# A change to a kernel

A Trainium2 kernel in raw Bass. Each change is traced through the code before it is run; then its result is given, and at the end why.

## The inputs

From the reference program:

~~~python
kernel_name = 'mk_macaron_d2_jaxref_r8_c91a48'
~~~

The reference program's inputs, by name, type and shape:

~~~text
L0_attn_x: float32 [2, 1024, 256]
L0_attn_w_qkv: float32 [6144, 256]
L0_attn_w_out: float32 [256, 2048]
L0_ffn_w_gate_up: float32 [2048, 256]
L0_ffn_w_proj: float32 [256, 1024]
L1_attn_W_Q: float32 [256, 256]
L1_attn_W_K: float32 [256, 256]
L1_attn_W_V: float32 [256, 256]
L1_ffn_gate_w: float32 [8, 256]
L1_ffn_gate_b: float32 [8]
L1_ffn_W1: float32 [8, 128, 256]
L1_ffn_W2: float32 [8, 256, 128]
L1_ffn_W3: float32 [8, 128, 256]
L1_ffn_Ws1: float32 [128, 256]
L1_ffn_Ws2: float32 [256, 128]
L1_ffn_Ws3: float32 [128, 256]
~~~

## The kernel

This version passes the check below. Parts that the changes do not touch are left out, as marked.

~~~python
import math
from collections import namedtuple
import numpy as np
import concourse.bass as bass
from concourse import mybir
from concourse.alu_op_type import AluOpType as ALU
B, S, D = 2, 1024, 256
P = 128
TT = S // P
DC = D // P
HALF = 512
NHALF = S // HALF
TPH = HALF // P
HEADS, HD = 16, 128
PAIRS = HEADS // 2
FF = 4 * D
FT = FF // P
# ... lines 18 to 23 left out
RMS_EPS = float(np.finfo(np.float32).eps)
SM_SCALE = 1.0 / math.sqrt(HD)
def shape_tables():
# ... lines 27 to 33 left out
    half = D // 2
# ... lines 35 to 39 left out
    down = (f(1.0) / scale).astype(f)
# ... lines 41 to 49 left out
class Signal:
    def __init__(self, sem, stages, per_pair, per_head, first):
        self.sem, self.stages, self.per_pair, self.per_head, self.first = sem, stages, per_pair, per_head, first
# ... lines 53 to 59 left out
    def before(self, b, stage):
        return sum(B * count for count, _ in self.stages[:stage]) + b * self.stages[stage][0]
    def in_pair(self, p, i):
        return self.first + p * self.per_pair + i
    def in_head(self, n, i):
        return n * self.per_head + i
def build_program(nc, x, w_qkv, w_out, w_gu, w_proj, W_Q, W_K, W_V, gate_w, gate_b, W1, W2, W3, Ws1, Ws2, Ws3,
                  t_rope, t_xpos, t_decay, t_small, t_ident, t_ones, out):
    f32, f32r, bf16, fp16 = mybir.dt.float32, mybir.dt.float32r, mybir.dt.bfloat16, mybir.dt.float16
# ... lines 69 to 72 left out
    place = {"at": base}
    size_of = {f32: 4, f32r: 4, bf16: 2, fp16: 2}
    def sb(name, shape, dt):
        n = size_of[dt]
        for s in shape[1:]:
            n *= s
        t = nc.alloc_sbuf_tensor_at(name, list(shape), dt, offset=place["at"])
        place["at"] += -(-n // 32) * 32
        return t
# ... lines 82 to 127 left out
    ones = small[:, 0:1]
# ... lines 129 to 149 left out
    q_thr = sb("q_thr", [P, NG], f32)
    top_setup = place["at"]
# ... lines 152 to 157 stand in the diff
    sq_sum = sb("sq_sum", [P, NHALF, 2, HALF], f32)
    ms4 = sb("ms4", [P, TT], f32)
    inv05 = sb("inv05", [P, TT], f32)
    top_ffn = place["at"]
    place["at"] = phase0
    lgT = sb("lgT", [NE, S], f32)
# ... lines 164 to 195 left out
    top_ret = place["at"]
    place["at"] = wffn_at
    at_lo = sb("at_lo", [P, TT, HALF], f32r)
    assert place["at"] <= wffn_at + 16384
    place["at"] = top_setup
    w_all = [sb("w_all0", [P, HEADS, D], f32)]
    place["at"] = max(place["at"], top_moe)
# ... lines 203 to 217 stand in the diff
    oT_hi = sb("oT_hi", [P, 2, D], f32r)
    oT_lo = sb("oT_lo", [P, 2, D], f32r)
# ... lines 220 to 225 stand in the diff
    nbias = sb("nbias", [P, 16], f32)
    rsum = sb("rsum", [P, 16], f32)
# ... lines 228 to 230 left out
    rope = sb("rope", [P, 2, S], f32)
    top_att = place["at"]
# ... lines 233 to 240 left out
    X_STAGES = [(TT, TT), (HEADS * TT, 2 * TT), (TT, TT), (NX * TT, NX * TT), (TT, TT), (NX * TT, NX * TT)]
    LN_X = [FFN_X[0], ATT_X, FFN_X[1], MOE_X[0], RET_X, MOE_X[1]]
    NLN = len(LN_X)
    def x_final(b, l, t):
        if l in (4, NLN):
            return x_added.before(0, l - 1) + TPH * down_no[NX - 1, NHALF * b + t // TPH] + t % TPH + 1
        return x_added.at(b, LN_X[l] - TT + t + 1)
    PHASES = [(b, half) for b in range(B) for half in range(NHALF)]
    NS = len(PHASES) * FT
    AFTER_UP = {2: 0, 3: 1, 5: 2, 7: 3}
# ... lines 251 to 257 stand in the diff
    BLOCKS = SLOTS // 4
    PV_LAG = 7
    P_EXP = 15
    QKO = [2, 3, 0, 1]
    PRE_QKO = [2, 0, 3, 1]
    QK_READY = {0: 3, 4: 4, 8: 7, 12: 8}
    W_ORDER = [1, 0, 2]
    Side = namedtuple("Side", "name d i bank after")
# ... lines 266 to 283 left out
    SIDES = {}
    SIDES["even"] = {**always,
        11: [Side("wo", 0, 0, 7, op7)],
        12: [Side("qk", 1, 3, 6, ("qk", 1, 2)), Side("op", 0, 0, 7, ("wo", 0, 0))]}
    SIDES["odd"] = {**always,
        1: [Side("w", 1, 1, 7, op2)],
        2: [Side("qk", 0, 6, 6, ("qk", 0, 5)), Side(*op3, 7, ("w", 1, 1))],
        7: [Side("w", 1, 0, 7, op5)],
        8: [Side("qk", 1, 1, 6, ("qk", 1, 0)), Side(*op6, 7, ("w", 1, 0))],
# ... lines 293 to 300 stand in the diff
        5: [Side("ln", 1, 1, 7, ("ln", 1, 0))],
        6: [Side("ln", 1, 2, 6, ("qk", 0, 7))],
        7: [Side("v", 0, 2, 7, ("ln", 1, 1))],
        8: [Side("qk", 1, 0, 6, ("ln", 1, 2)), Side("v", 0, 3, 7, ("v", 0, 2))],
        9: [Side("ln", 1, 3, 7, ("v", 0, 3))],
        10: [Side("qk", 1, 1, 6, ("qk", 1, 0)), Side("v", 1, 0, 7, ("ln", 1, 3))],
# ... lines 307 to 339 left out
    with ctx:
        def signal(name, per_b=0, per_pair=0, stages=1, per_head=0, first=0):
            parts = [(per_b // stages, per_b // stages)] * stages if isinstance(per_b, int) else per_b
            return Signal(ctx.enter_context(nc.semaphore(name)), parts, per_pair, per_head, first)
        two_banks = [ctx.enter_context(nc.psum_tensor(f"banks{i}", [P, 2 * HALF], f32)) for i in range(4)]
        bank = [two_banks[i // 2][:, (i % 2) * HALF:(i % 2 + 1) * HALF] for i in range(8)]
# ... lines 346 to 354 left out
        x_added = signal("x_added", X_STAGES, SLOTS, first=B * TT)
# ... lines 356 to 366 left out
        sq_psum, ms_ready, inv_ready = (signal(n, per_head=len(PHASES)) for n in ("sq_psum", "ms_ready", "inv_ready"))
# ... lines 368 to 391 left out
        w_psum, w_hi_done, w_lo_done = (signal(n, per_head=3) for n in ("w_psum", "w_hi_done", "w_lo_done"))
        wo_psum, wo_hi_done, wo_lo_done = (signal(n, per_head=1) for n in ("wo_psum", "wo_hi_done", "wo_lo_done"))
        rope_shift = signal("rope_shift", 0, 2 * 8)
        qk_psum, rope_cos_done, rope_b, rope_sum, qk_hi, qk_lo = (
            signal(n, 0, 8) for n in ("qk_psum", "rope_cos_done", "rope_b", "rope_sum", "qk_hi", "qk_lo"))
        v_psum, v_hi_done, v_lo_done = (signal(n, 0, 4) for n in ("v_psum", "v_hi_done", "v_lo_done"))
# ... lines 398 to 542 left out
        def _(pool):
            def rsqrt_ln(b, l, half):
                pool.wait_ge(ln_var.sem, ln_var.at(b, NHALF * l + half + 1))
                tiles = slice(half * TPH, (half + 1) * TPH)
                nc.gpsimd.tensor_tensor(rstd[:, b, tiles], ve[:, b, tiles], neg_half[:, tiles], ALU.pow).then_inc(ln_rstd.sem, 1)
# ... lines 548 to 550 left out
            def ffn(f, l):
                def lo(s):
                    pool.wait_ge(h_hi_done.sem, h_hi_done.in_head(f, s + 1))
                    at = (slice(None), s // FT % NHALF, s % FT, slice(None))
                    nc.gpsimd.tensor_tensor(hT_lo[at], ff_h[:, s % 3, :], fl(hT_hi[at]), ALU.subtract).then_inc(h_lo_pool.sem, 1)
                def sum_squares(s):
# ... lines 557 to 563 left out
                    nc.gpsimd.tensor_tensor(sq_sum[:, phase % NHALF, ht % 2, :], sq_sum[:, phase % NHALF, (ht - 1) % 2, :], ff_sq[:, s % 2, :],
                                            ALU.add).then_inc(sq_added.sem, 1)
                def rsqrt_rms(phase):
                    pool.wait_ge(ms_ready.sem, ms_ready.in_head(f, phase + 1))
                    tiles = slice(phase % NHALF * TPH, (phase % NHALF + 1) * TPH)
                    nc.gpsimd.tensor_tensor(inv05[:, tiles], ms4[:, tiles], neg_half[:, tiles], ALU.pow).then_inc(inv_ready.sem, 1)
# ... lines 570 to 593 left out
            def rope_lo(j, c):
                r, k = j // 4, QKO[j % 4]
                cols = slice(k % 2 * HALF, (k % 2 + 1) * HALF)
                pool.wait_ge(qk_hi.sem, c(qk_hi, j + 1))
                nc.gpsimd.tensor_tensor(QK_lo[:, r, k // 2, cols], rp_q[:, j % 2, :], QK_hi[:, r, k // 2, cols],
                                        ALU.subtract).then_inc(qk_lo.sem, 1)
            def attention_pair(body, base):
# ... lines 601 to 604 left out
                def probs_lo(z, d):
                    k = ((base + d) * SLOTS + z) % 3
                    pool.wait_ge(ph_done.sem, of(ph_done, z + 1, d))
                    nc.gpsimd.tensor_tensor(Pl[:, z % 4, :], Pm[:, k, :], Ph[:, z % 4, :], ALU.subtract).then_inc(pl_done.sem, 1)
                def sides_of(s):
                    if s >= 0:
                        return [side for side in SIDES[body][s] if side.name == "qk"]
                    if has_before(body):
                        return [side._replace(d=side.d - 1) for side in SIDES[body_of(base - 1)][s + SLOTS] if side.name == "qk"]
                    return []
                for s in range(SLOTS if has_slots(body) else 1):
                    if has_slots(body):
                        for side in sides_of(s - 1):
# ... lines 618 to 631 stand in the diff
            def attention():
                pool.wait_ge(rope_in.sem, 16)
                def pre(sig, i):
                    return sig.in_pair(0, i)
                for j in range(4):
# ... lines 637 to 644 stand in the diff
                    attention_pair("odd" if p % B else "even", p)
                attention_pair("last", NP - 1)
                attention_pair("tail", NP)
            def experts(m, l):
                rsqrt_ln(1, l, 0)
                rsqrt_ln(1, l, 1)
                for i, (e, c) in enumerate(UPS):
                    slot = (m * NX + e) % LAG
                    pool.wait_ge(mo_hi_done.sem, mo_hi_done.in_head(m, i + 1))
                    nc.gpsimd.tensor_tensor(mT_lo[:, slot, c, :], mo_h[:, i % 2, :], mT_hi[:, slot, c, :],
                                            ALU.subtract).then_inc(mo_lo_done.sem, 1)
# ... lines 656 to 658 left out
            def rotation(b, groups):
                for g in groups:
# ... lines 661 to 663 left out
                    nc.gpsimd.tensor_tensor(rot[:, g % 2, 0, :], rot[:, g % 2, 0, :], rot[:, g % 2, 1, :], ALU.subtract).then_inc(r_even.sem, 1)
                    for n, (which, chunk) in enumerate(((2, 1), (0, 0))):
                        pool.wait_ge(r_qhi.sem, r_qhi.at(b, 2 * g + n + 1))
                        nc.gpsimd.tensor_tensor(rq_lo[:, m, chunk, cols], rot[:, g % 2, which, :], fl(rq_hi[:, m, chunk, cols]),
                                                ALU.subtract).then_inc(r_qlo.sem, 1)
            def retention(b, l):
# ... lines 670 to 673 left out
                for i, (nh, mt, c0) in enumerate(RET_STEPS):
                    pool.wait_ge(r_athi.sem, r_athi.at(b, i + 1))
                    nc.gpsimd.tensor_tensor(at_lo[:, mt, c0:], ra_[:, i % 4, c0:], fl(at_hi[:, mt, c0:]),
                                            ALU.subtract).then_inc(r_atlo.sem, 1)
# ... lines 678 to 688 left out
        def _(act):
# ... lines 690 to 722 left out
            def ffn(f, l):
# ... lines 724 to 728 left out
                def hi(s):
                    act.wait_ge(h_ready.sem, h_ready.in_head(f, s + 1))
                    nc.scalar.activation(hT_hi[:, s // FT % NHALF, s % FT, :], ff_h[:, s % 3, :], copy).then_inc(h_hi_done.sem, 1)
                def square(s):
                    phase, ht = s // FT, s % FT
                    if ht > 2:
                        act.wait_ge(sq_added.sem, sq_added.in_head(f, phase * (FT - 1) + ht - 2))
                    elif ht and phase:
                        act.wait_ge(sq_added.sem, sq_added.in_head(f, phase * (FT - 1)))
                    to = ff_sq[:, s % 2, :] if ht else sq_sum[:, phase % NHALF, 0, :]
                    nc.scalar.activation(to, ff_h[:, s % 3, :], ACT.Square).then_inc(h_sq_done.sem, 1)
                for s in range(NS):
                    phase, ht = s // FT, s % FT
                    silu(s)
                    if s:
                        hi(s - 1)
                        square(s - 1)
                    if phase == 0 and ht == 3:
                        ln_hi(0, l, 1)
                    if phase in (1, 2) and ht == 6:
# ... lines 749 to 760 stand in the diff
                act.wait_ge(w_psum.sem, ready)
                act.wait_ge(w_scales.sem, N_SCALES)
                nc.scalar.activation(aT_hi[:, m].rearrange("p c o -> p (c o)"), src, copy,
                                     scale=w_inv[:, m:m + 1]).then_inc(w_hi_done.sem, 1)
            def values_hi(k, i, src, ready):
                act.wait_ge(v_psum.sem, ready)
                nc.scalar.activation(V_hi[:, k, 2 * i:2 * i + 2, :].rearrange("p t o -> p (t o)"), src, copy).then_inc(v_hi_done.sem, 1)
# ... lines 768 to 771 left out
            def rope_hi(j, summed, order=QKO):
                r, k = j // 4, order[j % 4]
                act.wait_ge(rope_sum.sem, summed)
                nc.scalar.activation(QK_hi[:, r, k // 2, k % 2 * HALF:(k % 2 + 1) * HALF], rp_q[:, j % 2, :],
                                     copy).then_inc(qk_hi.sem, 1)
            def attention_pair(body, base):
# ... lines 778 to 834 left out
                for s in range(SLOTS if has_slots(body) else TAIL):
# ... lines 836 to 841 left out
                    if has_slots(body):
                        if s == 0 and body == "first":
                            rope_hi(3, of(rope_sum, 4))
                        for side in sides_of(s - 2):
                            rope_hi(side.i, of(rope_sum, side.i + 1, side.d))
# ... lines 847 to 849 left out
            def attention():
                def pre(sig, i):
# ... lines 852 to 866 stand in the diff
                    attention_pair("odd" if p % B else "even", p)
                attention_pair("last", NP - 1)
                attention_pair("tail", NP)
# ... lines 870 to 915 left out
            def retention_weights_hi(part):
                act.wait_ge(ret_in.sem, 16 * 3)
                if part == 2:
                    nc.scalar.activation(r_hi[:, part], r_raw[:, part], copy, scale=l_inv[:, 2:3]).then_inc(r_hi_done.sem, 1)
# ... lines 920 to 964 left out
        def _(dve):
# ... lines 966 to 970 left out
            def ln_variance(b, l, half):
                step = [(NHALF * l + half) * N_LN_STEPS]
                tiles = slice(half * TPH, (half + 1) * TPH)
# ... lines 974 to 990 left out
            def ln_normalise(b, l, half, tiles=range(TPH)):
                dve.wait_ge(ln_rstd.sem, ln_rstd.at(b, NHALF * l + half + 1))
                for t in (half * TPH + j for j in tiles):
                    nc.vector.tensor_scalar(XN[:, t, :], X[:, b, t, :], mean[:, b, t:t + 1], rstd[:, b, t:t + 1],
                                            ALU.subtract, ALU.mult).then_inc(xn_ready.sem, 1)
# ... lines 996 to 1001 left out
            def part(i, n, q):
# ... lines 1003 to 1064 left out
            def gate_weights_split():
                nc.vector.tensor_scalar(gwT_hi[:], gwT[:], w_inv[:, 3:4], None, ALU.mult).then_inc(gw_split.sem, 1)
                dve.wait_ge(gw_split.sem, 1)
                nc.vector.scalar_tensor_tensor(gwT_lo[:], gwT[:], w_inv[:, 3:4], gwT_hi[:], ALU.mult, ALU.subtract).then_inc(gw_split.sem, 1)
            def late_norm_sums():
                dve.wait_ge(l_squared.sem, N_SQUARES)
                nc.vector.tensor_reduce(l_sum[:, 0:2], l_sq[:], AX, ALU.add).then_inc(l_step.sem, 1)
                nc.vector.tensor_tensor(l_sum[:, 2:3], l_sq_r[:, 0:1], l_sq_r[:, 1:2], ALU.add).then_inc(l_step.sem, 1)
# ... lines 1073 to 1094 left out
            def expert_weights_lo(q):
                dve.wait_ge(mo_whi.sem, 2 * q + 1)
                nc.vector.scalar_tensor_tensor(w13_lo[q % LAG][:].rearrange("p a c i -> p (a c i)"), bank[6], l_inv[:, 0:1],
                                               w13_hi[q % LAG][:].rearrange("p a c i -> p (a c i)"), ALU.mult,
                                               ALU.subtract).then_inc(mo_wlo.sem, 1)
                dve.wait_ge(mo_whi.sem, 2 * q + 2)
                nc.vector.scalar_tensor_tensor(w2_lo[q % LAG][:], bank[7][:, 0:D], l_inv[:, 1:2], w2_hi[q % LAG][:],
                                               ALU.mult, ALU.subtract).then_inc(mo_wlo.sem, 1)
            def ffn(f, l):
# ... lines 1104 to 1113 left out
                def lo(s):
                    dve.wait_ge(h_hi_done.sem, h_hi_done.in_head(f, s + 1))
                    at = (slice(None), s // FT % NHALF, s % FT, slice(None))
                    nc.vector.tensor_tensor(hT_lo[at], ff_h[:, s % 3, :], fl(hT_hi[at]), ALU.subtract).then_inc(h_lo_done.sem, 1)
# ... lines 1118 to 1124 stand in the diff
                    src = bank[END_BANKS[f][j] if phase == len(PHASES) - 1 else 4 + j % 2]
                    dve.wait_ge(inv_ready.sem, inv_ready.in_head(f, phase + 1))
                    dve.wait_ge(down_ready.sem, down_ready.in_head(f, phase * TPH + j + 1))
                    nc.vector.scalar_tensor_tensor(X[:, b, t, :], src[:, 0:D], inv05[:, t:t + 1], X[:, b, t, :],
                                                   ALU.mult, ALU.add).then_inc(x_added.sem, 1)
                    ln_statistics(b, l + 1, t)
                ln_variance(0, l, 1)
                for s in range(NS):
# ... lines 1133 to 1175 left out
                    if f == 1 and phase == 1:
                        if ht == 1:
                            late_norm_maximum()
                        if ht == 4:
# ... lines 1180 to 1196 stand in the diff
                nc.vector.scalar_tensor_tensor(aT_lo[:, m].rearrange("p c o -> p (c o)"), src, w_inv[:, m:m + 1],
                                               aT_hi[:, m].rearrange("p c o -> p (c o)"), ALU.mult,
                                               ALU.subtract).then_inc(w_lo_done.sem, 1)
            def values_lo(k, i, src, ready):
                dve.wait_ge(v_hi_done.sem, ready)
                to, of = (x[:, k, 2 * i:2 * i + 2, :].rearrange("p t o -> p (t o)") for x in (V_lo, V_hi))
                nc.vector.tensor_tensor(to, src, of, ALU.subtract).then_inc(v_lo_done.sem, 1)
            def rope_cos(j, src, shifted, order=QKO):
                half = order[j % 4] % 2
                dve.wait_ge(rope_shift.sem, shifted)
                nc.vector.tensor_tensor(src, src, rope[:, 0, half * HALF:(half + 1) * HALF], ALU.mult).then_inc(rope_cos_done.sem, 1)
            def rope_add(j, src, c):
# ... lines 1209 to 1214 stand in the diff
                def of_head(sig, i, d=0):
                    return sig.in_head((base + d) // B, i)
                def maximum(z):
# ... lines 1218 to 1220 left out
                    nc.vector.tensor_scalar(nbias[:, z:z + 1], nmax[:, z:z + 1], s_scale[:], P_EXP * math.log(2.0),
                                            ALU.mult, ALU.add).then_inc(bias_done.sem, 1)
# ... lines 1223 to 1225 left out
                def out_lo(w, d):
                    dve.wait_ge(o_hi_done.sem, of(o_hi_done, w + 1, d))
                    nc.vector.tensor_tensor(O_lo[:], bank[4 + w % 2], fl(O_hi[:]), ALU.subtract).then_inc(o_lo_done.sem, 1)
                def second_part(side):
                    src = bank[side.bank]
                    if side.name == "qk":
                        rope_cos(side.i, src, of(rope_shift, 2 * (side.i + 1), side.d))
                        dve.wait_ge(qk_lo.sem, of(qk_lo, side.i - 1, side.d))
# ... lines 1234 to 1241 left out
                    elif side.name == "wo":
                        dve.wait_ge(wo_hi_done.sem, of_head(wo_hi_done, 1))
                        nc.vector.scalar_tensor_tensor(oT_lo[:].rearrange("p r d -> p (r d)"), src, w_back[:, 2:3],
                                                       fl(oT_hi[:].rearrange("p r d -> p (r d)")), ALU.mult,
                                                       ALU.subtract).then_inc(wo_lo_done.sem, 1)
                def add_head(side):
                    dve.wait_ge(op_psum.sem, of(op_psum, side.i + 1, side.d))
                    dve.wait_ge(rinv_done.sem, of(rinv_done, side.i // 2 + 1, side.d))
                    for j in range(2):
# ... lines 1251 to 1253 left out
                        nc.vector.scalar_tensor_tensor(X[:, of_x, t, :], bank[side.bank][:, j * D:(j + 1) * D], rinv[:, q:q + 1],
                                                       X[:, of_x, t, :], ALU.mult, ALU.add).then_inc(x_added.sem, 1)
                        if body in ("last", "tail") and side.d < 0 and q >= TT:
                            ln_statistics(of_x, 2, t)
# ... lines 1258 to 1263 stand in the diff
                        second_part(side if s else side._replace(d=side.d - 1))
                    if body != "tail" and block_done(s, body):
# ... lines 1266 to 1269 left out
                        if s > 1 and has_slots(body):
                            sum_inverse(s // 4 - 1, 0)
# ... lines 1272 to 1309 stand in the diff
                    attention_pair("odd" if p % B else "even", p)
                attention_pair("last", NP - 1)
                attention_pair("tail", NP)
# ... lines 1313 to 1359 left out
            def experts(m, l):
# ... lines 1361 to 1367 left out
                def add(n):
                    e, c = DOWNS[n]
                    b, half = c // NHALF, c % NHALF
                    for i in range(2):
                        dve.wait_ge(mo_down.sem, mo_down.in_head(m, 2 * n + i + 1))
                        src = bank[down_bank[n] + i]
                        for j in range(2):
                            t = half * TPH + 2 * i + j
                            weight = dw05[:, b, t, e:e + 1] if e < NE else mo_back05[:]
                            nc.vector.scalar_tensor_tensor(X[:, b, t, :], src[:, j * D:(j + 1) * D], weight, X[:, b, t, :],
                                                           ALU.mult, ALU.add).then_inc(x_added.sem, 1)
                            if m == 0 and e == NX - 1:
                                ln_statistics(b, l + 1, t)
# ... lines 1381 to 1417 left out
            def retention_weights_lo(part):
# ... lines 1419 to 1425 left out
                for odd in range(2):
                    cols = slice(odd * P, (odd + 1) * P)
                    dve.wait_ge(r_hi_done.sem, 2 * part + odd + 1)
                    nc.vector.scalar_tensor_tensor(r_lo[:, part, :, cols], raw[:, :, :, odd], l_inv[:, 2:3], r_hi[:, part, :, cols],
                                                   ALU.mult, ALU.subtract).then_inc(r_lo_done.sem, 1)
            def rotation(b, groups):
                for g in groups:
# ... lines 1433 to 1451 left out
                    nc.vector.tensor_tensor(to[:, 2, :], odd, to[:, 2, :], ALU.add).then_inc(r_odd.sem, 1)
            def retention(b, l):
                def v_lo(t):
                    dve.wait_ge(r_vhi.sem, r_vhi.at(b, t + 1))
                    nc.vector.tensor_tensor(rv_lo[:, t, :], bank[4 + t % 4][:, 0:D], fl(rv_hi[:, t, :]), ALU.subtract).then_inc(r_vlo.sem, 1)
# ... lines 1457 to 1466 left out
                def add(t):
                    dve.wait_ge(r_out.sem, r_out.at(b, t + 1))
                    nc.vector.scalar_tensor_tensor(X[:, b, t, :], bank[MIX_BANK[b][t]][:, 0:D], l_back[:, 2:3], X[:, b, t, :],
                                                   ALU.mult, ALU.add).then_inc(x_added.sem, 1)
                    ln_statistics(b, l + 1, t)
# ... lines 1472 to 1492 left out
                for t in range(TPH, TT):
                    add(t)
                    if t >= TPH + 2 and b == B - 1:
# ... lines 1496 to 1503 stand in the diff
            for b in range(B):
# ... lines 1505 to 1507 left out
        def _(pe):
            nc.disable_value_cache = False
            def split3(to, hi, lo, rhs_hi, rhs_lo, first, last):
# ... lines 1511 to 1529 left out
            for i, (c, r0) in enumerate(SETUP_GU):
# ... lines 1531 to 1533 left out
                pe.wait_ge(quant_step[r0 // FT].sem, N_QUANT)
# ... lines 1535 to 1549 left out
            def x_ready(b, l, half):
                pe.wait_ge(xT_done.sem, xT_done.at(b, l * LN_GROUPS + DC * (half + 1)))
            def ffn(f, l):
# ... lines 1553 to 1555 left out
                else:
                    pe.wait_ge(exp_done.sem, exp_done.in_pair(NP - 1, SLOTS))
# ... lines 1558 to 1571 left out
                def squares(phase):
                    pe.wait_ge(sq_added.sem, sq_added.in_head(f, (phase + 1) * (FT - 1)))
# ... lines 1574 to 1580 stand in the diff
                    n, half, rows = phase * TPH + j, phase % NHALF, slice(j * P, (j + 1) * P)
# ... lines 1582 to 1592 stand in the diff
                            s = phase * FT + ht
                            if ht in POOL_LO:
# ... lines 1595 to 1598 left out
                        last = nc.tensor.matmul(to[:, 0:D], hT_lo[:, half, ht, rows], WpT[:, ht, :], start=False, stop=ht == FT - 1)
                    last.then_inc(down_ready.sem, 1)
                for s in range(NS):
                    phase, ht = s // FT, s % FT
                    up(s)
                    if phase == 0 and ht == 2:
                        if f:
                            pe.wait_ge(x_added.sem, x_added.before(0, l))
# ... lines 1607 to 1622 left out
                    if phase and ht == SQUARES_AFTER:
                        squares(phase - 1)
                    if phase and ht in AFTER_UP:
                        down(phase - 1, AFTER_UP[ht])
                if f == 0:
                    for i in range(3):
# ... lines 1629 to 1644 stand in the diff
                    for r in range(2):
                        last = nc.tensor.transpose(to[:, (c * 2 + r) * P:(c * 2 + r + 1) * P],
                                                   a_raw[:, m, r, c * P:(c + 1) * P], ident[:])
                last.then_inc(w_psum.sem, 1)
            def project(b, j, to, order=QKO):
                r, m, half = j // 4, order[j % 4] // 2, order[j % 4] % 2
                head = slice(r * HD, (r + 1) * HD)
                for c in range(DC):
                    last = split3(to, aT_hi[:, m, c, head], aT_lo[:, m, c, head], x16[:, b, c, half, 0, :], x16[:, b, c, half, 1, :],
                                  c == 0, c == DC - 1)
                last.then_inc(qk_psum.sem, 1)
            def values(b, i, to):
                for t in (2 * i, 2 * i + 1):
                    half, rows = t // TPH, slice(t % TPH * P, (t % TPH + 1) * P)
                    for c in range(DC):
                        last = split3(to[:, t % 2 * 2 * HD:(t % 2 + 1) * 2 * HD], x16[:, b, c, half, 0, rows], x16[:, b, c, half, 1, rows],
                                      aT_hi[:, 2, c, :], aT_lo[:, 2, c, :], c == 0, c == DC - 1)
                last.then_inc(v_psum.sem, 1)
            def attention_pair(body, base):
# ... lines 1664 to 1667 left out
                def scores_of(z):
                    r, q = z // TT, slice(z % TT * P, (z % TT + 1) * P)
                    if z in QK_READY:
                        pe.wait_ge(qk_lo.sem, of(qk_lo, QK_READY[z]))
# ... lines 1672 to 1682 left out
                def times_v(part, d):
# ... lines 1684 to 1692 left out
                    if w == 0:
                        pe.wait_ge(v_lo_done.sem, of(v_lo_done, quarter + 1, d))
                    for kt in (2 * quarter, 2 * quarter + 1):
                        done = split3(bank[4 + w % 2], V_hi[:, (base + d) % 2, kt, hw], V_lo[:, (base + d) % 2, kt, hw], PT_hi[:, w % 2, kt, :], PT_lo[:, w % 2, kt, :],
                                      kt == 0, kt == TT - 1)
# ... lines 1698 to 1704 stand in the diff
                    elif name == "v":
                        pe.wait_ge(v_lo_done.sem, of(v_lo_done, i + 1, d))
                    elif name == "w":
                        pe.wait_ge(w_lo_done.sem, of_head(w_lo_done, W_ORDER.index(i) + 1, d))
                    elif name == "ln":
# ... lines 1710 to 1713 left out
                def side_work(side):
                    to, d, i = bank[side.bank], side.d, side.i
                    bank_free(side.after)
                    if side.name == "qk":
                        pe.wait_ge(w_lo_done.sem, of_head(w_lo_done, W_ORDER.index(QKO[i % 4] // 2) + 1, d))
# ... lines 1719 to 1746 left out
                for s in range(SLOTS if has_slots(body) else TAIL):
                    if has_slots(body):
                        scores_of(s)
                    part, d = pv_part(s)
                    if has_before(body) if d else has_slots(body):
# ... lines 1752 to 1775 stand in the diff
                for p in range(2, NP - 1):
                    attention_pair("odd" if p % B else "even", p)
                attention_pair("last", NP - 1)
                attention_pair("tail", NP)
            def expert_weights(q):
                k = N_NORM_LOADS + q
                pe.wait_ge(moe_in[k % 2].sem, 48 * (k // 2 + 1))
                if q:
                    pe.wait_ge(mo_wlo.sem, 2 * q)
                for a in range(2):
                    for c in range(DC):
                        last = nc.tensor.transpose(bank[6][:, (a * DC + c) * EI:(a * DC + c + 1) * EI],
                                                   moe_raw[:, k % 2, a, c * P:(c + 1) * P], ident[:])
                last.then_inc(mo_wT.sem, 1)
                for c in range(DC):
                    last = nc.tensor.transpose(bank[7][:, c * P:(c + 1) * P], moe_raw[:, k % 2, 2, c * EI:(c + 1) * EI], ident[:])
                last.then_inc(mo_wT.sem, 1)
            def experts(m, l):
# ... lines 1794 to 1808 left out
                def down(n):
# ... lines 1810 to 1820 left out
                    for i in range(2):
                        if down_before[n] is not None:
                            pe.wait_ge(x_added.sem, x0 + 4 * down_before[n] + 2 * (i + 1))
# ... lines 1824 to 1896 left out
            def retention(b, l):
# ... lines 1898 to 1918 left out
                def mix(t):
# ... lines 1920 to 1922 left out
                    elif t < TPH + 2:
                        pe.wait_ge(x_added.sem, x_added.at(b, RET_X + t - 3))
# ... lines 1925 to 1935 left out
                pe.wait_ge(x_added.sem, x_added.before(b, l))
# ... lines 1937 to 1949 left out
                pe.wait_ge(x_added.sem, x_added.at(b, RET_X + TPH))
# ... lines 1951 to 1957 left out
                for t in range(TPH, TT):
                    mix(t)
                    if t >= TPH + 2 and b == B - 1:
# ... lines 1961 to 1968 stand in the diff
            for b in range(B):
# ... lines 1970 to 1987 left out
~~~

## The check

Each version is built for the chip and then run in the instruction-level simulator with its race detector on. The run must end, and the outputs must be finite and agree with the reference within bounds. A version can fail by a data race, a semaphore race, a deadlock, NaN or inf, wrong values, a read of memory that it has not written, or a refusal by the build. The simulator fills memory that was never written with NaN and refuses most reads of bytes that still belong to an earlier tile.

## Change 1, to the kernel above

~~~diff
--- before.py
+++ after.py
@@ -152,6 +152,7 @@
     place["at"] = phase0
     ff_s = sb("ff_s", [P, 2, HALF], f32)
     ff_h = sb("ff_h", [P, 3, HALF], f32)
+    hT_at = place["at"]
     hT_hi = sb("hT_hi", [P, NHALF, FT, HALF], f32r)
     hT_lo = sb("hT_lo", [P, NHALF, FT, HALF], f32r)
     ff_sq = sb("ff_sq", [P, 2, HALF], f32)
@@ -203,15 +204,15 @@
     w_all += [sb(f"w_all{m}", [P, HEADS, D], f32) for m in (1, 2)]
     top_norm = place["at"]
     place["at"] = phase0
-    PT_hi = sb("PT_hi", [P, 2, TT, HALF], fp16)
-    PT_lo = sb("PT_lo", [P, 2, TT, HALF], fp16)
+    Pl = sb("Pl", [P, 4, S], fp16)
+    place["at"] = hT_at
     QK_hi = sb("QK_hi", [P, 2, 2, S], fp16)
     QK_lo = sb("QK_lo", [P, 2, 2, S], fp16)
+    PT_hi = sb("PT_hi", [P, 2, TT, HALF], fp16)
     V_hi = sb("V_hi", [P, 2, TT, 2 * HD], fp16)
     V_lo = sb("V_lo", [P, 2, TT, 2 * HD], fp16)
+    PT_lo = sb("PT_lo", [P, 2, TT, HALF], fp16)
     Ph = sb("Ph", [P, 4, S], fp16)
-    Pl = sb("Pl", [P, 4, S], fp16)
-    rp_q = sb("rp_q", [P, 2, HALF], f32)
     place["at"] = max(place["at"], top_ffn)
     aT_hi = sb("aT_hi", [P, 3, DC, 2 * HD], fp16)
     aT_lo = sb("aT_lo", [P, 3, DC, 2 * HD], fp16)
@@ -220,6 +221,7 @@
     O_hi = sb("O_hi", [P, HALF], f32r)
     O_lo = sb("O_lo", [P, HALF], f32r)
     Pm = sb("Pm", [P, 3, S], f32)
+    rp_q = sb("rp_q", [P, 2, HALF], f32)
     rp_s = sb("rp_s", [P, 2, HALF], f32)
     rp_b = sb("rp_b", [P, 2, HALF], f32)
     nmax = sb("nmax", [P, 16], f32)
@@ -251,7 +253,8 @@
     SQUARES_AFTER = 2
     POOL_LO = (2, 4, 6)
     N_POOL_LO = len(POOL_LO)
-    END_BANKS = [(4, 6, 7, 5), (4, 2, 3, 5)]
+    END_BANKS = [(7, 6, 7, 6), (4, 2, 3, 5)]
+    END_SQUARES = [6, 5]
     def lo_by_pool(s):
         return s // FT * N_POOL_LO + sum(ht < s % FT for ht in POOL_LO)
     SLOTS = 2 * TT
@@ -293,8 +296,8 @@
         9: [Side("w", 1, 2, 7, op6)],
         10: [Side("qk", 1, 2, 6, ("qk", 1, 1)), Side(*op7, 7, ("w", 1, 2))]}
     SIDES["first"] = {
-        0: [Side("qk", 0, 4, 6, ("v", 0, 1))],
-        1: [Side("qk", 0, 5, 7, ("v", 0, 0))],
+        0: [Side("qk", 0, 4, 6, ("ffn", 0, 3))],
+        1: [Side("qk", 0, 5, 7, ("ffn", 0, 2))],
         2: [Side("qk", 0, 6, 6, ("qk", 0, 4))],
         3: [Side("ln", 1, 0, 7, ("qk", 0, 5))],
         4: [Side("qk", 0, 7, 6, ("qk", 0, 6))],
@@ -618,14 +621,16 @@
                             c = (lambda sig, i, d=side.d: of(sig, i, d))
                             pool.wait_ge(rope_sum.sem, c(rope_sum, side.i - 1))
                             rope_sine(side.i, c)
+                    if body == "first" and s in (1, 2):
+                        rsqrt_ln(1, 1, s - 1)
                     if s:
                         probs_lo(s - 1, 0)
                     elif has_before(body):
                         probs_lo(SLOTS - 1, -1)
                     if has_slots(body):
-                        if s == 0 and body == "first":
-                            rope_lo(3, of)
                         for side in sides_of(s - 3):
+                            if body == "first" and side.d == 0:
+                                continue
                             rope_lo(side.i, lambda sig, i, d=side.d: of(sig, i, d))
                     if body == "last" and s == 8:
                         rsqrt_ln(0, 2, 0)
@@ -637,8 +642,6 @@
                     if j >= 2:
                         pool.wait_ge(rope_sum.sem, pre(rope_sum, j - 1))
                     rope_sine(j, pre, PRE_QKO)
-                for half in range(NHALF):
-                    rsqrt_ln(1, 1, half)
                 attention_pair("first", 0)
                 attention_pair("second", 1)
                 for p in range(2, NP - 1):
@@ -749,12 +752,15 @@
                         ln_hi(1, l, phase - 1)
                     if phase == 3 and ht in (3, 7):
                         ln_hi(0, l + 1, ht // 4)
-                hi(NS - 1)
-                square(NS - 1)
                 if f == 0:
-                    for i in range(3):
-                        weights_hi(W_ORDER[i], bank[i], w_psum.in_head(0, i + 1))
+                    weights_hi(W_ORDER[0], bank[0], w_psum.in_head(0, 1))
+                    hi(NS - 1)
+                    weights_hi(W_ORDER[1], bank[1], w_psum.in_head(0, 2))
+                    square(NS - 1)
+                    weights_hi(W_ORDER[2], bank[2], w_psum.in_head(0, 3))
                 else:
+                    hi(NS - 1)
+                    square(NS - 1)
                     expert_weights_hi(0)
                     expert_weights_hi(1)
             def weights_hi(m, src, ready):
@@ -852,15 +858,15 @@
                     return sig.in_pair(0, i)
                 rope_shift_step(0, bank[3], pre(qk_psum, 1))
                 rope_shift_step(1, bank[0], pre(qk_psum, 2))
-                values_hi(0, 0, bank[7], pre(v_psum, 1))
                 rope_hi(0, pre(rope_sum, 1), PRE_QKO)
-                rope_hi(1, pre(rope_sum, 2), PRE_QKO)
-                values_hi(0, 1, bank[6], pre(v_psum, 2))
                 act.wait_ge(rope_b.sem, pre(rope_b, 1))
                 rope_shift_step(2, bank[4], pre(qk_psum, 3))
+                rope_hi(1, pre(rope_sum, 2), PRE_QKO)
                 act.wait_ge(rope_b.sem, pre(rope_b, 2))
                 rope_shift_step(3, bank[5], pre(qk_psum, 4))
+                values_hi(0, 0, bank[1], pre(v_psum, 1))
                 rope_hi(2, pre(rope_sum, 3), PRE_QKO)
+                values_hi(0, 1, bank[2], pre(v_psum, 2))
                 attention_pair("first", 0)
                 attention_pair("second", 1)
                 for p in range(2, NP - 1):
@@ -1118,7 +1124,7 @@
                 def mean_squares(phase):
                     dve.wait_ge(sq_psum.sem, sq_psum.in_head(f, phase + 1))
                     tiles = slice(phase % NHALF * TPH, (phase % NHALF + 1) * TPH)
-                    nc.vector.tensor_scalar(ms4[:, tiles], bank[5][:, D:D + TPH], 4.0 / FF, 4 * RMS_EPS, ALU.mult, ALU.add).then_inc(ms_ready.sem, 1)
+                    nc.vector.tensor_scalar(ms4[:, tiles], bank[END_SQUARES[f] if phase == len(PHASES) - 1 else 5][:, D:D + TPH], 4.0 / FF, 4 * RMS_EPS, ALU.mult, ALU.add).then_inc(ms_ready.sem, 1)
                 def add(phase, j):
                     b, half = PHASES[phase]
                     t = half * TPH + j
@@ -1180,17 +1186,21 @@
                             late_norm_guarded()
                     if f == 1 and phase == 2 and ht == 2:
                         late_scales()
+                if f == 0:
+                    weights_lo(W_ORDER[0], bank[0], w_hi_done.in_head(0, 1))
+                    lo(NS - 1)
+                    weights_lo(W_ORDER[1], bank[1], w_hi_done.in_head(0, 2))
+                    add(len(PHASES) - 2, 3)
+                    weights_lo(W_ORDER[2], bank[2], w_hi_done.in_head(0, 3))
+                    mean_squares(len(PHASES) - 1)
+                    return (lambda j: add(len(PHASES) - 1, j))
                 lo(NS - 1)
                 add(len(PHASES) - 2, 3)
-                if f == 0:
-                    for i in range(3):
-                        weights_lo(W_ORDER[i], bank[i], w_hi_done.in_head(0, i + 1))
-                else:
-                    expert_weights_lo(0)
+                expert_weights_lo(0)
                 mean_squares(len(PHASES) - 1)
                 for j in range(TPH):
                     add(len(PHASES) - 1, j)
-                    if f and j == 1:
+                    if j == 1:
                         expert_weights_lo(1)
             def weights_lo(m, src, ready):
                 dve.wait_ge(w_hi_done.sem, ready)
@@ -1209,6 +1219,11 @@
                 dve.wait_ge(rope_cos_done.sem, c(rope_cos_done, j + 1))
                 dve.wait_ge(rope_b.sem, c(rope_b, j + 1))
                 nc.vector.tensor_tensor(rp_q[:, j % 2, :], src, rp_b[:, j % 2, :], ALU.add).then_inc(rope_sum.sem, 1)
+            def first_rope_lo(j):
+                k = (PRE_QKO if j < 4 else QKO)[j % 4]
+                part = (slice(None), j // 4, k // 2, slice(k % 2 * HALF, (k % 2 + 1) * HALF))
+                dve.wait_ge(qk_hi.sem, qk_hi.in_pair(0, j + 1))
+                nc.vector.tensor_tensor(QK_lo[part], rp_q[:, j % 2, :], QK_hi[part], ALU.subtract).then_inc(qk_lo.sem, 1)
             def attention_pair(body, base):
                 def of(sig, i, d=0):
                     return sig.in_pair(base + d, i)
@@ -1258,6 +1273,12 @@
                 for s in range(SLOTS if has_slots(body) else TAIL):
                     if has_slots(body):
                         maximum(s)
+                    if body == "first" and s == 0:
+                        first_rope_lo(3)
+                    if body == "first" and s >= 2:
+                        for side in SIDES["first"][s - 2]:
+                            if side.name == "qk" and side.d == 0:
+                                first_rope_lo(side.i)
                     if body == "tail" and block_done(s, body):
                         out_lo(*block_done(s, body))
                     for side in SIDES[body][s - 1] if s else SIDES[body_of(base - 1)][SLOTS - 1] if has_before(body) else []:
@@ -1272,38 +1293,35 @@
                     for side in SIDES[body][s]:
                         if side.name == "op":
                             add_head(side)
-                    if body == "first" and s in (1, 4):
-                        ln_normalise(1, 1, (1, 4).index(s))
+                    if body == "first" and s < NHALF:
+                        ln_variance(1, 1, s)
+                    if body == "first" and 1 <= s <= 4:
+                        ln_normalise(1, 1, (s - 1) // 2, range((s - 1) % 2 * 2, (s - 1) % 2 * 2 + 2))
                     if body == "last" and s == 7:
                         ln_variance(0, 2, 0)
                     if body == "last" and s == 9:
                         ln_normalise(0, 2, 0)
-            def attention():
+            def attention(last_down):
                 def pre(sig, i):
                     return sig.in_pair(0, i)
-                def rope_lo(j):
-                    k = PRE_QKO[j]
-                    part = (slice(None), 0, k // 2, slice(k % 2 * HALF, (k % 2 + 1) * HALF))
-                    dve.wait_ge(qk_hi.sem, pre(qk_hi, j + 1))
-                    nc.vector.tensor_tensor(QK_lo[part], rp_q[:, j % 2, :], QK_hi[part], ALU.subtract).then_inc(qk_lo.sem, 1)
                 dve.wait_ge(rope_in.sem, 16)
                 rope_cos(0, bank[3], pre(rope_shift, 2), PRE_QKO)
+                last_down(0)
+                rope_add(0, bank[3], pre)
                 rope_cos(1, bank[0], pre(rope_shift, 4), PRE_QKO)
-                rope_add(0, bank[3], pre)
                 rope_add(1, bank[0], pre)
-                values_lo(0, 0, bank[7], pre(v_hi_done, 1))
-                rope_lo(0)
-                rope_lo(1)
+                first_rope_lo(0)
                 rope_cos(2, bank[4], pre(rope_shift, 6), PRE_QKO)
-                dve.wait_ge(qk_lo.sem, pre(qk_lo, 1))
+                last_down(1)
+                first_rope_lo(1)
                 rope_add(2, bank[4], pre)
-                rope_lo(2)
-                values_lo(0, 1, bank[6], pre(v_hi_done, 2))
                 rope_cos(3, bank[5], pre(rope_shift, 8), PRE_QKO)
-                dve.wait_ge(qk_lo.sem, pre(qk_lo, 2))
+                values_lo(0, 0, bank[1], pre(v_hi_done, 1))
+                first_rope_lo(2)
                 rope_add(3, bank[5], pre)
-                for half in range(NHALF):
-                    ln_variance(1, 1, half)
+                values_lo(0, 1, bank[2], pre(v_hi_done, 2))
+                for j in (2, 3):
+                    last_down(j)
                 attention_pair("first", 0)
                 attention_pair("second", 1)
                 for p in range(2, NP - 1):
@@ -1496,8 +1514,7 @@
                         expert_weights_lo(NX + t - TPH - 2)
             for t in range(TPH, TT):
                 ln_statistics(0, 0, t)
-            ffn(0, 0)
-            attention()
+            attention(ffn(0, 0))
             ffn(1, 2)
             experts(0, 3)
             rotation(0, (0, 1))
@@ -1574,7 +1591,7 @@
                     if phase:
                         pe.wait_ge(x_added.sem, x_added.before(0, l) + TPH * phase)
                     for j in range(TPH):
-                        last = nc.tensor.matmul(bank[5][:, D + j:D + j + 1], sq_sum[:, phase % NHALF, (FT - 1) % 2, j * P:(j + 1) * P], ones,
+                        last = nc.tensor.matmul(bank[END_SQUARES[f] if phase == len(PHASES) - 1 else 5][:, D + j:D + j + 1], sq_sum[:, phase % NHALF, (FT - 1) % 2, j * P:(j + 1) * P], ones,
                                                 start=True, stop=True)
                     last.then_inc(sq_psum.sem, 1)
                 def down(phase, j):
@@ -1582,11 +1599,9 @@
                     to = bank[4 + j % 2]
                     if phase == len(PHASES) - 1:
                         to = bank[END_BANKS[f][j]]
-                        if j == 1 and f == 0:
-                            x_ready(0, l + 1, 1)
-                    if n >= 2 and (phase < len(PHASES) - 1 or j == 0):
+                    if n >= 2 and (phase < len(PHASES) - 1 or j == 0 or f == 0):
                         pe.wait_ge(x_added.sem, x_added.before(0, l) + n - 1)
-                    if (END_BANKS[f][j] if phase == len(PHASES) - 1 else 4 + j % 2) == 5:
+                    if (END_BANKS[f][j] == END_SQUARES[f] if phase == len(PHASES) - 1 else j % 2):
                         pe.wait_ge(ms_ready.sem, ms_ready.in_head(f, phase + 1))
                     for ht in range(FT):
                         if j == 0:
@@ -1629,16 +1644,17 @@
                         pe.wait_ge(h_ready.sem, h_ready.in_head(f, NS - 1 + i // 2))
                         pe.wait_ge(a_in[W_ORDER[i]].sem, a_in[W_ORDER[i]].in_head(0, 16))
                         weights(W_ORDER[i], bank[i])
-                else:
                     x_ready(0, l + 1, 1)
-                    expert_weights(0)
+                    return (lambda j: down(len(PHASES) - 1, j)), (lambda: squares(len(PHASES) - 1))
+                x_ready(0, l + 1, 1)
+                expert_weights(0)
                 down(len(PHASES) - 1, 0)
                 squares(len(PHASES) - 1)
                 for j in range(1, TPH):
-                    if f and j == 1:
+                    if j == 1:
                         pe.wait_ge(h_ready.sem, h_ready.in_head(f, NS))
                     down(len(PHASES) - 1, j)
-                    if f and j == 1:
+                    if j == 1:
                         expert_weights(1)
             def weights(m, to):
                 for c in range(DC):
@@ -1698,7 +1714,9 @@
                     done.then_inc(pv_done.sem, 1)
                 def bank_free(after):
                     name, d, i = after
-                    if name == "op":
+                    if name == "ffn":
+                        pe.wait_ge(x_added.sem, x_added.before(0, 1) - TPH + i + 1)
+                    elif name == "op":
                         pe.wait_ge(x_added.sem, of(x_added, 2 * (i + 1), d))
                     elif name == "qk":
                         pe.wait_ge(rope_sum.sem, of(rope_sum, i + 1, d))
@@ -1752,24 +1770,30 @@
                         times_v(part, d)
                     for side in SIDES[body][s]:
                         side_work(side)
-            def attention():
+            def attention(ffn_end):
+                last_down, last_squares = ffn_end
                 def pre(sig, i):
                     return sig.in_pair(0, i)
-                x_ready(0, 1, 0)
+                last_down(0)
                 pe.wait_ge(w_lo_done.sem, w_lo_done.in_head(0, 1))
                 project(0, 0, bank[3], PRE_QKO)
                 pe.wait_ge(w_lo_done.sem, w_lo_done.in_head(0, 2))
                 project(0, 1, bank[0], PRE_QKO)
-                pe.wait_ge(x_added.sem, x_added.before(0, 1))
+                last_squares()
+                pe.wait_ge(x_added.sem, x_added.before(0, 1) - TPH)
+                project(0, 2, bank[4], PRE_QKO)
+                last_down(1)
+                project(0, 3, bank[5], PRE_QKO)
                 pe.wait_ge(w_lo_done.sem, w_lo_done.in_head(0, 3))
-                values(0, 0, bank[7])
-                values(0, 1, bank[6])
-                x_ready(0, 1, 1)
-                project(0, 2, bank[4], PRE_QKO)
-                project(0, 3, bank[5], PRE_QKO)
+                values(0, 0, bank[1])
+                last_down(2)
+                values(0, 1, bank[2])
+                last_down(3)
                 pe.wait_ge(qk_lo.sem, pre(qk_lo, 2))
                 for z in range(2):
                     q, cols = slice(z * P, (z + 1) * P), slice(0, HALF)
+                    if z:
+                        pe.wait_ge(v_lo_done.sem, pre(v_lo_done, 2))
                     split3(two_banks[z][:, cols], QK_hi[:, 0, 0, q], QK_lo[:, 0, 0, q], QK_hi[:, 0, 1, cols], QK_lo[:, 0, 1, cols], True, True)
                 attention_pair("first", 0)
                 attention_pair("second", 1)
@@ -1961,8 +1985,7 @@
                         if t == TPH + 2:
                             x_ready(of_x, l_next, 1)
                         expert_weights(NX + t - TPH - 2)
-            ffn(0, 0)
-            attention()
+            attention(ffn(0, 0))
             ffn(1, 2)
             experts(0, 3)
             rotation(0, (0, 1))
~~~

### Trace

1. The diff in order.
   - Layout: `hT_at` is added. `Pl` lies at `phase0`; QK, PT_hi, V, PT_lo and Ph start at `hT_at`. `rp_q` moves behind `Pm`.
   - Constants: `END_BANKS[0]` becomes (7,6,7,6) and `END_SQUARES` is [6,5].
   - `SIDES["first"]` slots 0 and 1 wait on "ffn".
   - Pool: `rsqrt_ln(1,1,·)` moves into slots 1 and 2, and `rope_lo` is dropped for pair 0.
   - Act: `weights_hi`, `hi(31)` and `square(31)` interleave; `values_hi` reads banks 1 and 2.
   - DVE: `mean_squares` changes bank, the `ffn(0)` end returns `add`, `first_rope_lo` is new, and variance and normalise spread over slots.
   - PE: squares and downs of phase 3 move into `attention`; `bank_free` gains "ffn".

2. Bytes from `phase0`. ff_s is 0..4096 and ff_h 4096..10240, so hT_at = 10240. Relative to hT_at:
   - hT_hi half 0 is 0..16384 and half 1 is 16384..32768; hT_lo half 0 is 32768..49152 and half 1 is 49152..65536; ff_sq is 65536..69632 and sq_sum 69632..77824.
   - QK_hi/lo fill 0..16384, PT_hi 16384..32768, V_hi/lo 32768..49152, PT_lo 49152..65536, Ph 65536..73728.
   - Phase 3 uses half 1, so the late downs read only PT bytes.
   - Both old and new end below top_ffn (88128), so `aT_hi` keeps its address. Tensors from rp_s onward rise by 4096; the total cannot be formed.

3. Could QK or V overwrite hT still being read? QK_hi is written after `rope_sum`, which follows `project(0,0)` on PE, behind every `down(2,·)`. PE matmuls complete in program order by the Trainium skill's TensorE page. V_hi follows `v_psum` in the same way. PT and Ph derive from exps of scores, behind `last_down(3)` and `last_squares()`. Pl covers ff_s and ff_h slots 0 and 1. Slot 31%3 = 1 is read by DVE `lo(31)`, which precedes the maxima that exp needs.

4. Return to `ffn(1,2)`. ff_s now overlays Pl and hT overlays QK/V. PE waits `exp_done.in_pair(NP - 1, SLOTS)`, and its ups stand behind the tail's PV matmuls, so silu and hi write afterwards.

5. End of ffn(0). PE: `weights` in banks 0, 1 (h_ready 31) and 2 (h_ready 32), then `x_ready(0,1,1)`. Act: weights_hi(1), hi(31), weights_hi(0), square(31), weights_hi(2). DVE: weights_lo, lo(31), weights_lo, add(2,3), weights_lo, mean_squares. Does a cycle arise? weights_hi needs only w_psum and scales; lo(31) needs hi(31). Neither needs a later PE item. mean_squares needs `last_squares`, which needs w_lo_done 1 and 2, x_added 12 and sq_added. All are issued before it on DVE or come from Act/Pool.

6. Phase 3 downs, n = 12..15, with `before(0,1)` = 16.
   - j=0: bank 7, x_added ≥ 11, after x_ready, which retires the layer-norm transposes.
   - j=1: bank 6, x_added ≥ 12, and `END_BANKS[f][j] == END_SQUARES[f]` waits for ms_ready 4, so the columns from D are read first.
   - j=2: bank 7, x_added ≥ 13, add(3,0) done.
   - j=3: bank 6, x_added ≥ 14, add(3,1) done.
   For f=1 the test picks bank 5 at j=3, as before; other phases take `j % 2`, bank 5.

7. Banks of the prelude. project 0 uses bank 3 (h_ready 32). project 1 uses bank 0 after w_lo_done 2. Projects 2 and 3 use banks 4 and 5 after x_added ≥ 12, which is add(2,3). values(0,0) uses bank 1, freed by w_lo_done 2; values(0,1) uses bank 2, freed by w_lo_done 3. Score z=0 enters bank 0 after qk_lo ≥ 2, and DVE's rope_add(1) precedes that. z=1 enters bank 2 after v_lo_done 2. That wait also frees bank 1 for score 0's second half.

8. Run of the prelude for a cycle. DVE rope_cos(0) needs project 0. add(3,0) needs inv_ready, from Pool after mean_squares. The end of Pool's ffn is left out. Rope_adds 0 and 1 follow. first_rope_lo(0) needs Act rope_hi(0). rope_cos(2) needs shift 6, from project 2, which PE issues before `last_down(1)`. add(3,1) then needs that down, whose ms_ready is met. first_rope_lo(1) needs rope_hi(1), after shift step 2. rope_cos(3) needs project 3. values_lo(0,1) needs PE `last_down(2)` past, thus x_added 13, already given. add(3,2) and add(3,3) need x_added at most 14. It runs to the end.

9. Removed waits: `dve.wait_ge(qk_lo.sem, pre(qk_lo, 1))` and its twin guarded rp_q reuse. rope_add(2) writes rp_q[0], read by first_rope_lo(0). `dve.wait_ge(rope_cos_done.sem, c(rope_cos_done, j + 1))` waits for rope_cos(2), issued after that read on a strict FIFO engine. rope_add(3) waits for rope_cos(3), issued after first_rope_lo(1). Act's reads are covered by the qk_hi waits within first_rope_lo. The two removals are harmless.

10. Pair "first". first_rope_lo handles 3 at s=0 and 4, 5, 6, 7 at s=2, 3, 4, 6. Act rope_hi at `s - 2` is the same slot. DVE's maximum(s) precedes it, so exp's bias is available. second_part at s=1 (i=4) needs qk_lo ≥ 3, given; at s=2 (i=5) it needs 4, given at s=0. PE needs 7 at z=8 and 8 at z=12, given at s=4 and s=6.

11. Two incrementers of qk_lo, a semaphore race? DVE gives 1..8. Pool's first is pair 1 i=0 (slot 8, Pool s=11), after `qk_hi` 9, after the rope_sum DVE issues at s=9, later than first_rope_lo(7). One order only. The skip `side.d == 0` applies only in body "first"; of the "qk" sides, no d=0 side remains in slots 13..15.

12. Norm. ln_variance(1,1,s) runs at DVE s=0 and 1; Pool rsqrt at s=1 and 2. DVE normalise at s=1 needs rstd half 0. Pool gives it after rope_sine(4), without needing DVE's s=1 end. Normalise runs (half 0: 0-1), (0: 2-3), (1: 0-1), (1: 2-3) at s=1..4: each tile once. PE's ln sides at slots 3, 5, 6 and 9 come late enough.

13. "ffn" frees: slot 0, bank 6, i=3 gives x_added ≥ 16; slot 1, bank 7, i=2 gives ≥ 15. These match add(3,3) and add(3,2), both before the pair on DVE.

14. Weighing. No printed line yields a fault. The riskiest new access is `last_down(1)` into bank 6 over the square sums, closed by the ms_ready wait; next is the rp_q reuse, closed by rope_cos_done. What remains open is the 4096-byte growth before `rope` and the left-out Act and Pool lines. The forecast is a pass.

Verdict before the run: it passes the check (chance of passing: 80 in 100).

### Result

The version passed the check. It also gave the right result on a Trainium2 chip.

## Why change 1 passed

A near version failed with a data race:

~~~text
PsumBankConflict: PSUM bank conflict (core 0): PE WRITE(banks1) and the earlier Activation READ(banks1) both use PSUM bank 2, partitions 0-31, and nothing orders them: the earlier instruction is Activation instruction #149 and engine PE is only synchronized with Activation instructions through #144.
Prior Instruction I-3468 : ACT Activation wait:S[v_psum]>=2 out=[dt.float16@V_hi_173_set+512:[[4096, 128], [1, 512]]] in=[dt.float32@banks1_set:[[1024, 128], [1, 512]], 0, 1, 0] func=ActivationFunctionType.Copy  update:S[v_hi_done]++1
[cut]
~~~

From that version to this one:

~~~diff
--- before.py
+++ after.py
@@ -622,4 +622,6 @@
                             pool.wait_ge(rope_sum.sem, c(rope_sum, side.i - 1))
                             rope_sine(side.i, c)
+                    if body == "first" and s in (1, 2):
+                        rsqrt_ln(1, 1, s - 1)
                     if s:
                         probs_lo(s - 1, 0)
@@ -641,6 +643,4 @@
                         pool.wait_ge(rope_sum.sem, pre(rope_sum, j - 1))
                     rope_sine(j, pre, PRE_QKO)
-                for half in range(NHALF):
-                    rsqrt_ln(1, 1, half)
                 attention_pair("first", 0)
                 attention_pair("second", 1)
@@ -1793,4 +1793,6 @@
                 for z in range(2):
                     q, cols = slice(z * P, (z + 1) * P), slice(0, HALF)
+                    if z:
+                        pe.wait_ge(v_lo_done.sem, pre(v_lo_done, 2))
                     split3(two_banks[z][:, cols], QK_hi[:, 0, 0, q], QK_lo[:, 0, 0, q], QK_hi[:, 0, 1, cols], QK_lo[:, 0, 1, cols], True, True)
                 attention_pair("first", 0)
~~~

The easiest place to break is the first score of z = 1. `two_banks[1][:, cols]` is bank 2, and the change now has `values(0, 1, bank[2])` fill that same bank. Act reads it in `values_hi(0, 1, bank[2], pre(v_psum, 2))` and DVE reads it in `values_lo(0, 1, bank[2], pre(v_hi_done, 2))`.

`pe.wait_ge(qk_lo.sem, pre(qk_lo, 2))` covers neither read, because Act issues `values_hi(0, 1, ...)` after `rope_hi(2, ...)`. The line that holds is `pe.wait_ge(v_lo_done.sem, pre(v_lo_done, 2))` under `if z:`. DVE's second value step waits for `v_hi_done` 2, so the wait orders both reads before the PE write.

The near version lacks that wait. Its message names exactly this pair: a PE write to banks1 against Act's read with `wait:S[v_psum]>=2` and output `V_hi`, with PE synchronized only through Act #144 while the read is #149. The rule is in the message and in the Trainium skill's PSUM page: two engines on one bank and quadrant must be ordered.

The near version also kept both `rsqrt_ln` calls ahead of the pair, while `ln_variance(1, 1, 1)` runs in DVE slot 1. That likely makes a cycle through `rope_b` (the caller of `rope_add` there is left out).

The trace in hindsight. Step 7 decided it: "z=1 enters bank 2 after v_lo_done 2". Step 14 ranked `last_down(1)` as the riskiest access instead, though the near run shows the z = 1 write was the exposed one. The recounts agree: hT_at 10240, top_ffn 88128 from `phase0`, x_added waits 11 to 14, and first_rope_lo for 4 to 7 at slots 2, 3, 4 and 6. Step 11's "no d=0 side remains in slots 13..15" rested on left-out lines, as did the end of Pool's ffn in step 8 and "come late enough" in step 12. The pass settles the open space total and shows that no deadlock or race was reported in those parts. The chip result was right as well.

To carry over. When intermediate results move to other PSUM banks, find the next PE write to each such bank and check that a wait before it covers every Act and DVE read there; a wait on an earlier Act or DVE product does not.
